# A change to a kernel

A Trainium2 kernel in raw Bass. Each change is traced through the code before it is run; then its result is given, and at the end why.

## The inputs

From the reference program:

~~~python
kernel_name = 'mk_decoder_postln_d2_seqx_r8_f0a696'
~~~

The reference program's inputs, by name, type and shape:

~~~text
x: float32 [2, 256, 256]
ctx_2048: float32 [2, 512, 256]
mask_BxS2_bk0: bool [2, 512]
L0_attn_W_qkv: float32 [768, 256]
L0_attn_W_out: float32 [256, 256]
L0_ffn_gate_w: float32 [8, 256]
L0_ffn_W: float32 [256, 256]
L0_ffn_atoms: float32 [64, 2048]
L0_ffn_expert_atom_weights: float32 [8, 64]
L0_ffn_importance: float32 [8, 2048]
L0_ffn_mask_idx: int32 [2048]
L1_attn_Wq: float32 [256, 256]
L1_attn_Wk: float32 [256, 256]
L1_attn_Wv: float32 [256, 256]
L1_attn_Wo: float32 [256, 256]
L1_xattn_Wq: float32 [256, 256]
L1_xattn_bq: float32 [256]
L1_xattn_Wkv: float32 [256, 512]
L1_xattn_bkv: float32 [512]
L1_xattn_Wp: float32 [256, 256]
L1_xattn_bp: float32 [256]
L1_ffn_w_gate: float32 [256, 64]
L1_ffn_w_shared_up: float32 [256, 128]
L1_ffn_w_shared_down: float32 [64, 256]
L1_ffn_w_up: float32 [64, 256, 64]
L1_ffn_w_down: float32 [64, 32, 256]
~~~

## The kernel

This version passes the check below. Parts that the changes do not touch are left out, as marked.

~~~python
import math
from contextlib import ExitStack
import numpy as np
import concourse.bass as bass
from concourse import mybir
from concourse.alu_op_type import AluOpType as ALU
ACT = mybir.ActivationFunctionType
AX = mybir.AxisListType
F32 = mybir.dt.float32
BF16 = mybir.dt.bfloat16
I32 = mybir.dt.int32
I16 = mybir.dt.int16
U32 = mybir.dt.uint32
U8 = mybir.dt.uint8
P = 128
B, S, D = 2, 256, 256
N = B * S
TT = N // P
DC = D // P
M = 512
MT = M // P
KT = B * MT
EPS_LN = 1e-5
EPS_LIN = 1e-9
E0, NA, NS = 8, 64, 2048
SJ = NS // P
# ... lines 27 to 38 left out
STAGES = 6
# ... lines 40 to 44 left out
def build(nc, t, out):
    with ExitStack() as ctx:
        def sb(name, shape, dt=F32):
            return ctx.enter_context(nc.sbuf_tensor(name, shape, dt))
        sems = {}
        def sem(name):
            if name not in sems:
                sems[name] = ctx.enter_context(nc.semaphore(name))
            return sems[name]
        ps = ctx.enter_context(nc.psum_tensor("ps", [P, 8 * 512], F32))
        def bank(k, n=1):
            return ps[:, 512 * k:512 * (k + n)]
        x_tok = [sb("x_even", [P, TT, D]), sb("x_odd", [P, TT, D])]
        xT = [sb("xT_even", [P, DC, N]), sb("xT_odd", [P, DC, N])]
        res = sb("res", [P, TT, D])
        stats = sb("stats", [P, TT, 6])
        meanvar = sb("meanvar", [P, TT, 2])
# ... lines 62 to 68 stand in the diff
        mask_u8 = sb("mask_u8", [P, B, M], U8)
        mask_add = sb("mask_add", [P, B, M])
        valid = sb("valid", [P, B])
        w_ffn0 = sb("w_ffn0", [P, DC, D])
        w_router0 = sb("w_router0", [P, DC, E0])
        wq1 = sb("wq1", [P, DC, D])
        wk1 = sb("wk1", [P, DC, D])
        wv1 = sb("wv1", [P, DC, D])
        wo1 = sb("wo1", [P, DC, D])
# ... lines 78 to 84 left out
        w_router1 = sb("w_router1", [P, DC, E1])
        w_su = sb("w_su", [P, DC, 2 * HS])
        w_sd = sb("w_sd", [HS, D])
        ident = sb("ident", [P, P])
        ident_b = sb("ident_b", [P, P], BF16)
        tri_b = sb("tri_b", [P, P], BF16)
        ones_b = sb("ones_b", [P, P], BF16)
        keep_state = sb("keep_state", [P, N])
        iota_row = sb("iota_row", [P, D])
# ... lines 94 to 99 stand in the diff
        head_rows = sb("head_rows", [H1, D])
        small = sb("small", [P, 2048])
        area = {"a": sb("area_a", [P, 12288]), "b": sb("area_b", [P, 14336])}
        taken = {"small": 0}
        area["small"] = small
        def carve(where, at, shape, dt=F32, rows=P):
            words = math.prod(shape) * mybir.dt.size(dt) // 4
            assert at + words <= area[where].shape[1], (where, at, shape)
            v = area[where][0:rows, at:at + words]
            if dt != F32:
                v = v.bitcast(dt)
            if len(shape) == 2:
                v = v.rearrange("p (a b) -> p a b", a=shape[0])
            if len(shape) == 3:
                v = v.rearrange("p (a b c) -> p a b c", a=shape[0], b=shape[1])
            return v
        def tiny(shape, dt=F32):
# ... lines 117 to 124 stand in the diff
        k_sum = carve("a", 7 * N, [N])
        phi_q = carve("a", 8 * N, [N])
        den = carve("a", 9 * N, [N])
        num = carve("a", 10 * N, [N])
        lin = carve("a", 11 * N, [DC, N])
        s2 = carve("a", 8 * N, [TT, M])
        p2 = carve("a", 0, [TT, M])
        pT2 = carve("a", 4 * M, [TT, MT, P])
        mx2, nb2, z2, rz2 = tiny([TT]), tiny([TT]), tiny([TT]), tiny([TT])
# ... lines 134 to 139 stand in the diff
        weighted = carve("b", 4 * NS + SJ * D, [NS], rows=E0)
        idx_col = sb("idx_col", [P, SJ], I32)
        row_id = tiny([SJ])
        mix = tiny([NA])[0:E0]
        mix_z = tiny([3])[0:E0]
        mixT = tiny([E0])[0:NA]
        vals = carve("a", 0, [2, N])
        prod = carve("a", 2 * N, [2, N])
# ... lines 148 to 162 left out
        kx = carve("a", 17 * N, [KT, D])
# ... lines 164 to 171 left out
        ivh = carve("b", 14 * N, [KT * HX, PAIR], BF16)
# ... lines 173 to 178 left out
        kam, ksc, krs = tiny([KT, HX]), tiny([KT, HX]), tiny([KT, HX])
# ... lines 180 to 184 left out
        pTx = carve("a", DC * E1 * 2 * HE + 3 * B * M, [2, KT * P], BF16)
# ... lines 186 to 203 left out
        def proj(i):
            return bank(6 + i // 2)[:, D * (i % 2):D * (i % 2) + D]
# ... lines 206 to 220 left out
            count = [0]
            def link(ins):
                count[0] += 1
                ins.then_inc(sem(name), 1)
                eng.wait_ge(sem(name), count[0])
            return link
        @block.sync
        def _(sp):
# ... lines 229 to 248 stand in the diff
            load("wq1", wq1[:], t["wq1"].rearrange(two, p=P), of="stage4")
            load("wk1", wk1[:], t["wk1"].rearrange(two, p=P), of="stage4")
            load("wv1", wv1[:], t["wv1"].rearrange(two, p=P), of="stage4")
            load("wo1", wo1[:], t["wo1"].rearrange(two, p=P), of="stage4")
            load("wqx", wqx[:], t["wqx"].rearrange(two, p=P), of="stage5")
            load("wpx", wpx[:], t["wpx"].rearrange(two, p=P), of="stage5")
            load("bqx", bqx[:], t["bqx"], of="stage5")
            load("bpx", bpx[:], t["bpx"], of="stage5")
            load("w_router1", w_router1[:], t["w_router1"].rearrange(two, p=P), of="stage6")
            load("w_su", w_su[:], t["w_su"].rearrange(two, p=P), of="stage6")
            load("w_sd", w_sd[:], t["w_sd"], of="stage6")
            if STAGES >= 6:
                sp.wait_ge(sem("qTx_ps"), HX // 2)
                load("w_up", w_up.rearrange("p c k h -> p (c k h)"), t["w_up"])
                sp.wait_ge(sem("px_ready"), TT * HX)
                sp.wait_ge(sem("ox_ps"), TT * HX)
                load("w_down", w_down, t["w_down"].rearrange("(g p) d -> p g d", p=P))
            for i in range(TT):
                sp.wait_ge(sem(f"x_ready{STAGES}"), i + 1)
                sp.dma_start(out[i * P:(i + 1) * P, :], x_tok[STAGES % 2][:, i, :]).then_inc(sem("out_done"), 16)
            sp.wait_ge(sem("out_done"), 16 * TT)
        @block.gpsimd
        def _(pool):
            link = linker(pool, "pool_chain")
            def select(buf, pattern, base, mult, op, fill):
                return pool.affine_select(out=buf, in_=buf, compare_op=op, fill=fill, base=base,
                                          pattern=pattern, channel_multiplier=mult)
            pool.iota(part_id[:], [[P, DC]], base=0, channel_multiplier=1, allow_small_or_imprecise_dtypes=True)
# ... lines 277 to 281 left out
            link(pool.iota(iota_row[:], [[1, D]], base=0, channel_multiplier=0, allow_small_or_imprecise_dtypes=True))
            pool.sem_inc(sem("first_const_ready"), 1)
# ... lines 284 to 306 left out
            pool.sem_inc(sem("const_ready"), 1)
            def linear_numerator(c):
                pool.wait_ge(sem("sums_ready"), c + 1)
                if c:
                    pool.wait_ge(sem("lin_ready"), c)
                pool.tensor_tensor(out=num, in0=phi_q, in1=kv_sum, op=ALU.mult).then_inc(sem("num_ready"), 1)
            def inverse_deviation(n, i):
                pool.wait_ge(sem("var_ready"), nth(n, i))
# ... lines 315 to 324 stand in the diff
                s = k % 2
                pool.wait_ge(sem("kr_ready"), k + 1)
                z = ks[:, s, :].rearrange("p (h d) -> p h d", h=HX)
                r = kr[:, s, :].rearrange("p (h d) -> p h d", h=HX)
                rest = kres[:, s, :].rearrange("p (h d) -> p h d", h=HX)
                part = kstack[:, s, :].rearrange("p (h w) -> p h w", h=HX)
                scale = ksc[:, k, :].unsqueeze(2).broadcast_to([P, HX, DHX])
                pool.tensor_tensor(out=z, in0=r, in1=scale, op=ALU.mult).then_inc(sem("ks_ready"), 1)
                pool.wait_ge(sem("ks_ready"), k + 1)
                if k >= 2:
                    pool.wait_ge(sem("kTx_ps"), k - 1)
                link(pool.tensor_copy(part[:, :, 0:DHX], z))
                link(pool.tensor_tensor(out=rest, in0=z, in1=part[:, :, 0:DHX], op=ALU.subtract))
                link(pool.tensor_copy(part[:, :, DHX:2 * DHX], rest))
# ... lines 339 to 344 stand in the diff
                    for k in range(KT):
                        stack_keys(k)
                if n == 5:
                    pool.wait_ge(sem("x_ready4"), TT)
                    pool.memset(qTx, 0.0).then_inc(sem("qTx_cleared"), 1)
                    pool.wait_ge(sem("in_stage5"), 4 * 16)
                    pool.wait_ge(sem("xT_ps"), nth(4, TT - 1))
                    pool.tensor_tensor(out=x_tok[0][:], in0=x_tok[0][:], in1=bpx[:].unsqueeze(1).broadcast_to([P, TT, D]),
                                       op=ALU.add).then_inc(sem("bias_added"), 1)
                    for u in range(TT * HX):
                        pool.wait_ge(sem("maxx_ready"), u + 1)
                        pool.tensor_scalar(nbx[:, u:u + 1], mxx[:, u:u + 1], -1.0, math.log(255.0),
                                           ALU.mult, ALU.add).then_inc(sem("biasx_ready"), 1)
                        if u > HX and u % HX == NORM_AT - 1:
                            inverse_deviation(5, u // HX - 1)
                for i in range(TT - 1 if n == 5 else 0, TT):
                    inverse_deviation(n, i)
                if n == 3 and STAGES > 3:
                    pool.wait_ge(sem("x_ready3"), TT)
                    pool.memset(v1, 0.0).then_inc(sem("v1_cleared"), 1)
                    pool.memset(ivh, 0.0).then_inc(sem("ivh_cleared"), 1)
# ... lines 366 to 382 stand in the diff
            for v in range(DC * B):
                c, half = divmod(v, B)
                act.wait_ge(sem("vTx_ps"), v + 1)
                act.activation(vTx[:, c, half * M:(half + 1) * M], bank(6 + v % 2), ACT.Identity,
                               bias=bvx[:, c:c + 1]).then_inc(sem("vTx_ready"), 1)
# ... lines 388 to 393 stand in the diff
                    slot = bank(4 + i % 2)[:, 0:D].rearrange("p (c t) -> p c t", c=DC)
                    act.activation(xT[n % 2][:, :, i * P:(i + 1) * P], slot, ACT.Copy).then_inc(sem(f"xT_ready{n}"), 1)
            def stage2():
                for i in range(TT):
                    act.wait_ge(sem("nb2_ready"), i + 1)
                    act.activation(p2[:, i, :], s2[:, i, :], ACT.Exp, bias=nb2[:, i:i + 1], scale=1.0 / 16,
                                   accum_out=z2[:, i:i + 1]).then_inc(sem("p2_ready"), 1)
                    if i:
# ... lines 402 to 406 left out
            def stage3():
                act.wait_ge(sem("xT_ready2"), TT)
                act.activation(x_parts[0], xT[0][:], ACT.Copy).then_inc(sem("x_high_ready"), 1)
                act.wait_ge(sem("gap0_ready"), 1)
                act.activation(exp0, gap0, ACT.Exp).then_inc(sem("exp0_ready"), 1)
                act.wait_ge(sem("gate0T_ps"), 1)
                act.activation(gate0T, bank(0)[0:E0, :], ACT.Copy).then_inc(sem("gate0T_ready"), 1)
                for j in range(SJ + 2):
                    if j < SJ:
# ... lines 416 to 424 left out
            def stage4():
# ... lines 426 to 431 left out
                for u in range(TT * H1 // HU):
# ... lines 433 to 437 left out
                    for j in range(HU):
                        a = act.activation(unit_p1(u)[:, j, 0:nk, :], s1[u % 2][:, j, 0:nk * P].rearrange("p (b k) -> p b k", b=nk),
                                           ACT.Exp, bias=nmx1[:, u % 2, j:j + 1], scale=-1.0,
                                           accum_out=z1[:, i, HU * g + j:HU * g + j + 1])
                    a.then_inc(sem("p1_ready"), 1)
            def stage5():
# ... lines 444 to 450 left out
                for u in range(TT * HX):
# ... lines 452 to 455 left out
                    act.activation(px[:, u % PX, :], sx[:, u % 3, :], ACT.Exp, bias=nbx[:, u:u + 1],
# ... lines 457 to 483 left out
            def stage6():
                act.wait_ge(sem("score1_ps"), 1)
                act.activation(score1.rearrange("p i e -> p (i e)"), bank(7)[:, 0:TT * E1], ACT.Sigmoid).then_inc(sem("score1_ready"), 1)
# ... lines 487 to 500 left out
            for n in range(1, STAGES + 1):
                if n > 1:
                    unit[n]()
                if n < STAGES:
                    to_xT(n)
        @block.tensor
        def _(pe):
            def dense(dst, lhsT, rhs, start=True, stop=True, **kw):
                for c in range(DC):
# ... lines 510 to 521 stand in the diff
            pe.wait_ge(sem("in_ctxT"), 16)
            pe.wait_ge(sem("in_keys"), 3 * 16)
            for v in range(DC * B):
                c, half = divmod(v, B)
                if v == 1:
                    pe.wait_ge(sem("mixT_ready"), 1)
                if v >= 2:
                    pe.wait_ge(sem("vTx_ready"), v - 1)
                dense(bank(6 + v % 2), lambda d: wkvx[:, d, D + c * P:D + (c + 1) * P],
                      lambda d: ctxT[:, d, half * M:(half + 1) * M]).then_inc(sem("vTx_ps"), 1)
            pe.wait_ge(sem("exp_ready"), 1)
            pe.wait_ge(sem("phi_ready"), 1)
            def keys(k):
                if k >= 2:
                    pe.wait_ge(sem("kx_out"), k - 1)
                dense(bank(k % 2)[:, 0:D], lambda d: ctxT[:, d, k * P:(k + 1) * P], lambda d: wkvx[:, d, 0:D]).then_inc(sem("kx_ps"), 1)
# ... lines 538 to 554 stand in the diff
                    if i >= 2:
                        pe.wait_ge(sem(f"xT_ready{n}"), i - 1)
                    for c in range(DC):
                        mm = pe.transpose(bank(4 + i % 2)[:, c * P:(c + 1) * P], x_tok[n % 2][:, i, c * P:(c + 1) * P], ident[:])
                    mm.then_inc(sem("xT_ps"), 1)
# ... lines 560 to 569 stand in the diff
                pe.wait_ge(sem("xT_ready1"), TT)
                for i in range(TT + 1):
                    if i < TT:
                        pe.wait_ge(sem("p2_ready"), i + 1)
                        if i >= 2:
                            pe.wait_ge(sem("pT2_ready"), i - 1)
                        for k in range(MT):
                            mm = pe.transpose(bank(4 + i % 2)[:, k * P:(k + 1) * P], p2[:, i, k * P:(k + 1) * P], ident[:])
                        mm.then_inc(sem("pT2_ps"), 1)
                    if i < NS // 512:
                        mix_atoms(i)
                    if i:
                        b = (i - 1) // (TT // B)
                        pe.wait_ge(sem("pT2_ready"), i)
                        for k in range(MT):
                            mm = pe.matmul(proj(i - 1), pT2[:, i - 1, k, :], ctx_tok[:, b * MT + k, :],
                                           start=k == 0, stop=k == MT - 1)
                        mm.then_inc(sem("proj2"), 1)
            def stage3():
# ... lines 589 to 591 left out
                for i in range(TT):
                    pe.wait_ge(sem("xT_ready2"), i + 1)
                    mm = dense(bank(0)[:, E0 * i:E0 * (i + 1)], tile_of(2, i), lambda c: w_router0[:, c, :])
                mm.then_inc(sem("logit0_ps"), 1)
                for i in range(TT):
                    dense(proj(i), tile_of(2, i), lambda c: w_ffn0[:, c, :], start=i % 2 == 0, stop=False,
                          skip_group_check=True)
                def gather(j):
                    if j >= 2:
                        pe.wait_ge(sem("prod_ready"), j - 1)
                    for c in range(DC):
                        for k, part in enumerate(x_parts):
                            pe.matmul(bank(2 if j % 2 else 1), col_hot[:, c, j:NS:SJ], part[:, c, :],
                                      start=c == 0 and k == 0, stop=c == DC - 1 and k == 2)
                def values(j):
                    if j >= 2:
                        pe.wait_ge(sem("vals_ready"), j - 1)
                    pe.matmul(bank(3 + j % 2 * 2), weighted[:, j:NS:SJ], gate0T, start=True, stop=True).then_inc(sem("vals_ps"), 1)
                def turn_keys(k):
                    pe.wait_ge(sem("kstack_ready"), k + 1)
                    if k:
                        pe.wait_ge(sem("kTx_ready"), k)
                    for c in range(HX // 2):
                        mm = pe.transpose(bank(4).bitcast(BF16)[:, c * P:(c + 1) * P], kstack[:, k % 2, c * P:(c + 1) * P], ident_b[:])
# ... lines 616 to 622 stand in the diff
                mm.then_inc(sem("gate0T_ps"), 1)
                pe.wait_ge(sem("x_parts_ready"), 1)
                gather(0)
                pe.wait_ge(sem("gate0T_ready"), 1)
                values(0)
                gather(1)
                values(1)
                for j in range(SJ):
                    pe.wait_ge(sem("prod_ready"), j + 1)
                    for i in range(TT):
                        mm = pe.matmul(proj(i), prod[:, j % 2, i * P:(i + 1) * P], row_hot[:, j, :],
                                       start=False, stop=j == SJ - 1, skip_group_check=True)
                        if j == SJ - 1:
                            mm.then_inc(sem("proj3"), 1)
                    if j < SJ - 1:
                        mm.then_inc(sem("prod_used"), 1)
                    if j + 2 < SJ:
# ... lines 640 to 643 left out
            def stage4():
                pe.wait_ge(sem("in_stage4"), 4 * 16)
                pe.wait_ge(sem("xT_ready3"), TT)
                for c in range(DC):
                    for k, w in ((0, wq1), (1, wk1)):
                        dense(bank(2 * c + k), lambda d: w[:, d, c * P:(c + 1) * P], lambda d: xT[1][:, d, :]).then_inc(sem("qk1_ps"), 1)
                for i in range(TT):
                    dense(bank(4 + i // 2)[:, D * (i % 2):D * (i % 2) + D], tile_of(3, i), lambda d: wv1[:, d, :]).then_inc(sem("v1_ps"), 1)
                for c in range(DC):
                    for k in range(KT):
# ... lines 654 to 704 left out
                def project(i):
                    pe.wait_ge(sem("att1_ready"), i + 1)
                    dense(bank(7)[:, 0:D], lambda c: attT1[:, i % 2, c, :], lambda c: wo1[:, c, :]).then_inc(sem("proj4"), 1)
# ... lines 708 to 729 left out
            def stage5():
                pe.wait_ge(sem("in_stage5"), 4 * 16)
                pe.wait_ge(sem("xT_ready4"), TT)
                for i in range(TT):
                    dense(bank(i // 2)[:, D * (i % 2):D * (i % 2) + D], tile_of(4, i), lambda d: wqx[:, d, :]).then_inc(sem("qx_ps"), 1)
# ... lines 735 to 746 left out
                pe.wait_ge(sem("kTx_ready"), KT)
# ... lines 748 to 757 left out
                def turn(u):
# ... lines 759 to 761 left out
                    for k in range(KT):
# ... lines 763 to 765 left out
                def apply(u):
# ... lines 767 to 770 left out
                    for k in range(KT):
                        mm = pe.matmul(dst, ivh[:, k * HX + h, :], pTx[:, u % 2, k * P:(k + 1) * P],
                                       start=h % 2 == 0 and k == 0, stop=h % 2 == 1 and k == KT - 1)
# ... lines 774 to 784 left out
                def project(i):
                    pe.wait_ge(sem("attx_ready"), i + 1)
                    dense(bank(6 + i % 2)[:, 0:D], lambda c: attTx[:, i % 2, c, :], lambda c: wpx[:, c, :]).then_inc(sem("proj5"), 1)
# ... lines 788 to 808 left out
            def stage6():
                pe.wait_ge(sem("in_stage6"), 3 * 16)
                for i in range(TT):
                    pe.wait_ge(sem("xT_ready5"), i + 1)
                    mm = dense(bank(7)[:, E1 * i:E1 * (i + 1)], tile_of(5, i), lambda c: w_router1[:, c, :])
                mm.then_inc(sem("score1_ps"), 1)
                def up(g):
                    if g >= 2:
                        pe.wait_ge(sem("hidden_ready"), g - 1)
                    xs = lambda c: xT[1][:, c, :]
                    rows = slice(P * g, P * (g + 1))
                    dense(bank(g % 2), lambda c: w_up[:, c, 0, rows], xs)
                    dense(bank(2 + g % 2), lambda c: w_up[:, c, 1, rows], xs).then_inc(sem("up_ps"), 1)
# ... lines 822 to 838 left out
                def down(g):
                    pe.wait_ge(sem("hidden_ready"), g + 1)
                    for i in range(TT):
                        mm = pe.matmul(proj(i), hidden[:, g % 2, i * P:(i + 1) * P], w_down[:, g, :],
                                       start=g == 0 and i % 2 == 0, stop=g == NG - 1, skip_group_check=True)
# ... lines 844 to 848 left out
                dense(bank(5), lambda c: w_su[:, c, :], lambda c: xT[1][:, c, :]).then_inc(sem("shared_ps"), 1)
# ... lines 850 to 858 left out
                for i in range(TT):
                    pe.matmul(proj(i), shared[:, i * P:(i + 1) * P], w_sd[:], start=False, stop=False, skip_group_check=True)
                down(1)
                for g in range(2, NG):
                    if g + 1 < NG:
                        up(g + 1)
                        spread_gates(g + 1)
                    down(g)
            unit = [None, None, stage2, stage3, stage4, stage5, stage6]
# ... lines 868 to 874 stand in the diff
            link = linker(dve, "dve_chain")
# ... lines 876 to 892 stand in the diff
                link(dve.tensor_reduce(valid[:], mask_add[:], AX.X, ALU.max))
                link(TS(mask_add[:], mask_add[:], -1.0, -16 * MASKED, ALU.add, ALU.mult))
            def weigh_entries():
                dve.wait_ge(sem("imp_ready"), 1)
                for k in range(NS // 512):
# ... lines 898 to 922 stand in the diff
            def norm_scale(n, i):
                dve.wait_ge(sem("rstd_ready"), nth(n, i))
                TS(x_tok[n % 2][:, i, :], res[:, i, :], meanvar[:, i, 0:1], rstd[:, i:i + 1],
                   ALU.subtract, ALU.mult).then_inc(sem(f"x_ready{n}"), 1)
            def norm(n, residual):
                for i in range(TT):
                    residual(i)
                    norm_stats(n, i)
# ... lines 931 to 933 left out
            def projected(n, i):
                dve.wait_ge(sem(f"proj{n}"), 2 * (i // 2) + 2)
            def residual1(i):
                projected(1, i)
                dve.wait_ge(sem("in_x"), 16)
                link(STT(out=res[:, i, :], in0=proj(i), scalar=16 ** -0.5, in1=x_tok[0][:, i, :], op0=ALU.mult, op1=ALU.add))
            def stage2():
                for i in range(TT):
                    dve.wait_ge(sem("s2_ps"), i + 1)
# ... lines 943 to 948 stand in the diff
                    link(TS(rz2[:, i:i + 1], rz2[:, i:i + 1], valid[:, i // (TT // B):i // (TT // B) + 1], None, ALU.mult))
            def residual2(i):
                projected(2, i)
                link(STT(out=res[:, i, :], in0=proj(i), scalar=rz2[:, i:i + 1], in1=x_tok[1][:, i, :], op0=ALU.mult, op1=ALU.add))
            def residual(n):
                def add(i):
                    projected(n, i)
                    link(TTN(out=res[:, i, :], in0=proj(i), in1=x_tok[(n - 1) % 2][:, i, :], op=ALU.add))
                return add
            def stage3():
                weigh_entries()
                dve.wait_ge(sem("logit0_ps"), 1)
                link(TS(logit0.rearrange("p i e -> p (i e)"), bank(0)[:, 0:TT * E0], -50.0, 50.0, ALU.max, ALU.min))
# ... lines 962 to 969 left out
                ids = iota_row[:, 0:E0].unsqueeze(1).broadcast_to([P, TT, E0])
                for k, hot_k in ((0, hot0), (1, hot1)):
                    link(TTN(out=hot_k, in0=idx0f[:, :, k:k + 1].broadcast_to([P, TT, E0]), in1=ids, op=ALU.is_equal))
                dve.wait_ge(sem("exp0_ready"), 1)
                link(TS(w10, exp0, 1.0, None, ALU.add))
                link(dve.reciprocal(w10, w10))
                link(TTN(out=w20, in0=w10, in1=exp0, op=ALU.mult))
                for hot_k, w in ((hot0, w10), (hot1, w20)):
                    link(TTN(out=hot_k, in0=hot_k, in1=w.unsqueeze(2).broadcast_to([P, TT, E0]), op=ALU.mult))
                TTN(out=gate0, in0=hot0, in1=hot1, op=ALU.add).then_inc(sem("gate0_ready"), 1)
                dve.wait_ge(sem("x_high_ready"), 1)
                link(TTN(out=x_rest, in0=xT[0][:], in1=x_parts[0], op=ALU.subtract))
                link(dve.tensor_copy(x_parts[1], x_rest))
                TTN(out=x_parts[2], in0=x_rest, in1=x_parts[1], op=ALU.subtract).then_inc(sem("x_parts_ready"), 1)
                def quantise(am, sc, rs):
                    link(TS(sc, am, 1.0 / 127, 1e-8, ALU.mult, ALU.max))
                    link(dve.reciprocal(rs, sc))
                def quantise_keys(k):
                    z = kx[:, k, :]
                    heads = z.rearrange("p (h d) -> p h d", h=HX)
                    dve.wait_ge(sem("kx_out"), k + 1)
                    link(TTN(out=z, in0=z, in1=bkx[:], op=ALU.add))
# ... lines 992 to 996 left out
                    link(TTN(out=r.rearrange("p (h d) -> p h d", h=HX), in0=heads,
                             in1=krs[:, k, :].unsqueeze(2).broadcast_to([P, HX, DHX]), op=ALU.mult))
                    link(TS(r, r, ROUND, ROUND, ALU.add, ALU.subtract))
                    TS(r, r, 127.0, -127.0, ALU.min, ALU.max).then_inc(sem("kr_ready"), 1)
                def quantise_values(c):
# ... lines 1002 to 1004 left out
                    link(TS(vr, vTx[:, c, :], vrs[:, c:c + 1], ROUND, ALU.mult, ALU.add))
                    link(TS(vr, vr, ROUND, 127.0, ALU.subtract, ALU.min))
                    link(TS(ivT[:, c, :], vr, -127.0, None, ALU.max))
                quantise_keys(0)
                for j in range(SJ):
# ... lines 1010 to 1012 left out
                    TTN(out=prod[:, j % 2, :], in0=bank(2 if j % 2 else 1), in1=vals[:, j % 2, :],
                        op=ALU.mult).then_inc(sem("prod_ready"), 1)
                    if j % 2 == 0 and j // 2 + 1 < KT:
# ... lines 1016 to 1018 left out
            def stage4():
                dve.wait_ge(sem("const_ready"), 1)
                link(dve.tensor_reduce(head_sel[:], head_of[:].rearrange("p g j -> p j g"), AX.X, ALU.add))
                dve.sem_inc(sem("head_sel_ready"), 1)
                link(dve.tensor_reduce(unit_sel[:], head_of[:], AX.X, ALU.add))
                link(TS(unit_sel[:], unit_sel[:], DH1 ** -0.5, None, ALU.mult))
                for c in range(DC):
                    dve.wait_ge(sem("qk1_ps"), 2 * c + 1)
                    for g in range(UC):
                        q = TS(qT1[:, c * UC + g, :], bank(2 * c), unit_sel[:, g:g + 1], None, ALU.mult)
# ... lines 1029 to 1038 left out
                def maxima(u):
# ... lines 1040 to 1043 left out
                    for j in range(HU):
                        m = dve.tensor_tensor_reduce(s1[u % 2][:, j, 0:nk * P].rearrange("p (b k) -> p b k", b=nk),
                                                     unit_s1(u)[:, 0:nk, j, :], window[:, 2 - nk:2, :], -1.0, -LOWEST,
                                                     ALU.add, ALU.min, nmx1[:, u % 2, j:j + 1])
# ... lines 1048 to 1055 left out
                def invert_z(i):
                    dve.wait_ge(sem("p1_ready"), H1 // HU * (i + 1))
                    dve.reciprocal(rz1[:, i, :], z1[:, i, :]).then_inc(sem("rz1_ready"), 1)
# ... lines 1059 to 1064 left out
                def normalise(i):
# ... lines 1066 to 1068 left out
                    TTN(out=a, in0=bank(7)[:, P:P + D], in1=a, op=ALU.mult).then_inc(sem("att1_ready"), 1)
                def add(i):
                    dve.wait_ge(sem("proj4"), i + 1)
                    TTN(out=res[:, i, :], in0=bank(7)[:, 0:D], in1=x_tok[1][:, i, :], op=ALU.add).then_inc(sem("res4_ready"), 1)
# ... lines 1073 to 1079 left out
                for c in range(DC):
                    dve.wait_ge(sem("iv_ps"), c + 1)
                    src = bank(6 + c).bitcast(BF16).rearrange("p (k g j d) -> p k g j d", k=KT, j=2, d=DHX)
                    dst = ivh.rearrange("p (k c g j) (l d) -> p k c g j l d", k=KT, c=DC, j=2, l=2)
# ... lines 1084 to 1086 left out
                for u in range(units):
# ... lines 1088 to 1099 left out
                    if i >= 0 and u % per == 5:
                        add(i)
# ... lines 1102 to 1108 left out
                add(TT - 1)
                norm_stats(4, TT - 1)
                norm_scale(4, TT - 1)
            def stage5():
                dve.wait_ge(sem("in_stage5"), 4 * 16)
                for i in range(0, TT, 2):
                    dve.wait_ge(sem("qx_ps"), i + 2)
                    TTN(out=qx[:, i:i + 2, :], in0=bank(i // 2).rearrange("p (i d) -> p i d", i=2),
                        in1=bqx[:].unsqueeze(1).broadcast_to([P, 2, D]), op=ALU.add).then_inc(sem("qx_ready"), 1)
# ... lines 1118 to 1123 left out
                link(TS(qsc_, qam_, scale / 127, 1e-8, ALU.mult, ALU.max))
                link(dve.reciprocal(qrs_, qsc_))
                link(TTN(out=heads, in0=heads, in1=qrs_.unsqueeze(2).broadcast_to([P, TT * HX, DHX]), op=ALU.mult))
                link(TS(flat, flat, scale, ROUND, ALU.mult, ALU.add))
                TS(flat, flat, ROUND, 127.0, ALU.subtract, ALU.min).then_inc(sem("q_rounded"), 1)
                dve.wait_ge(sem("q_rounded"), 1)
                stack = qstack.rearrange("p i (h w) -> p (i h) w", w=KW)
                for k in range(3):
                    q = TS(stack[:, :, k * DHX:(k + 1) * DHX], heads, -127.0, None, ALU.max)
# ... lines 1133 to 1137 left out
                def maximum(u):
# ... lines 1139 to 1141 left out
                    dve.tensor_tensor_reduce(sx[:, u % 3, :], bank(2 * (u % 2), 2), zero[:].broadcast_to([P, B * M]),
                                             qsc[:, u // HX, u % HX:u % HX + 1], LOWEST, ALU.add, ALU.max,
# ... lines 1144 to 1149 left out
                def invert_z(i):
                    dve.wait_ge(sem("px_ready"), HX * (i + 1))
                    dve.reciprocal(rzx[:, i, :], zx[:, i, :]).then_inc(sem("rzx_ready"), 1)
                def normalise(i):
                    dve.wait_ge(sem("zfx_ps"), i + 1)
                    a = attTx[:, i % 2].rearrange("p c q -> p (c q)")
                    TTN(out=a, in0=bank(6 + i % 2)[:, D:2 * D], in1=a, op=ALU.mult).then_inc(sem("attx_ready"), 1)
                def add(i):
                    dve.wait_ge(sem("proj5"), i + 1)
                    dve.wait_ge(sem("bias_added"), 1)
                    TTN(out=res[:, i, :], in0=bank(6 + i % 2)[:, 0:D], in1=x_tok[0][:, i, :], op=ALU.add).then_inc(sem("res5_ready"), 1)
# ... lines 1161 to 1164 left out
                for u in range(units):
# ... lines 1166 to 1169 left out
                    if u >= HX:
# ... lines 1171 to 1175 left out
                        if u % HX == 8:
                            add(i)
# ... lines 1178 to 1182 left out
                add(TT - 1)
                norm_stats(5, TT - 1)
                norm_scale(5, TT - 1)
            def stage6():
                dve.wait_ge(sem("score1_ready"), 1)
                ids = iota_row[:, 0:E1].unsqueeze(1).broadcast_to([P, TOPK, E1])
# ... lines 1189 to 1195 left out
                link(dve.tensor_reduce(sum1, top1[:, :, 0:TOPK], AX.X, ALU.add))
                link(dve.reciprocal(rsum1, sum1))
                for i in range(TT):
                    link(TTN(out=hot, in0=idx1f[:, i, 0:TOPK].unsqueeze(2).broadcast_to([P, TOPK, E1]), in1=ids, op=ALU.is_equal))
                    link(dve.tensor_reduce(picked[:, i, :], hot.rearrange("p k e -> p e k"), AX.X, ALU.add))
                    dve.tensor_copy(picked_b[:, i, :], picked[:, i, :]).then_inc(sem("picked_ready"), 1)
                link(TTN(out=gate1, in0=picked, in1=score1, op=ALU.mult))
                link(TTN(out=gate1, in0=gate1, in1=rsum1.unsqueeze(2).broadcast_to([P, TT, E1]), op=ALU.mult))
                dve.wait_ge(sem("count_ps"), 1)
                flat = gate1.rearrange("p i e -> p (i e)")
                STT(out=flat, in0=bank(6)[:, 0:TT * E1], scalar=float(CAP), in1=flat, op0=ALU.is_le, op1=ALU.mult).then_inc(sem("gate1_ready"), 1)
# ... lines 1207 to 1212 left out
                for g in range(NG):
                    s = g % 2
                    dve.wait_ge(sem("silu_ready"), g + 1)
                    link(TTN(out=gated[:, s, :], in0=bank(2 + s), in1=silu[:, s, :], op=ALU.mult))
# ... lines 1217 to 1219 left out
                    TTN(out=hidden[:, s, :], in0=bank(4 + s), in1=gated[:, s, :], op=ALU.mult).then_inc(sem("hidden_ready"), 1)
                    if g == 0:
                        dve.wait_ge(sem("silu_shared_ready"), 1)
                        TTN(out=shared, in0=bank(5)[0:HS, :], in1=silu_shared, op=ALU.mult).then_inc(sem("shared_ready"), 1)
            work = [None, None, stage2, stage3, stage4, stage5, stage6]
            adds = [None, residual1, residual2, residual(3), None, None, residual(6)]
            for n in range(1, STAGES + 1):
                if n > 1:
                    work[n]()
                if adds[n]:
                    norm(n, adds[n])
def _layout(a):
    def rows(v, shape):
        return np.broadcast_to(v, (P,) + shape)
# ... lines 1234 to 1241 stand in the diff
        "idx": idx, "idx_row": rows(idx, (NS,)),
        "wq1": a["L1_attn_Wq"].T, "wk1": a["L1_attn_Wk"].T, "wv1": a["L1_attn_Wv"].T, "wo1": a["L1_attn_Wo"].T,
        "wqx": a["L1_xattn_Wq"], "wkvx": a["L1_xattn_Wkv"], "wpx": a["L1_xattn_Wp"],
        "bqx": rows(a["L1_xattn_bq"], (D,)), "bkx": rows(a["L1_xattn_bkv"][0:D], (D,)),
        "bvx": a["L1_xattn_bkv"][D:2 * D].reshape(DC, P).T, "bpx": rows(a["L1_xattn_bp"], (D,)),
        "w_router1": a["L1_ffn_w_gate"], "w_su": a["L1_ffn_w_shared_up"], "w_sd": a["L1_ffn_w_shared_down"],
        "w_up": a["L1_ffn_w_up"].reshape(E1, DC, P, 2, HE).transpose(2, 1, 3, 0, 4).reshape(P, -1), "w_down": a["L1_ffn_w_down"].reshape(E1 * HE, D),
    }
def kernel(**inputs):
# ... lines 1251 to 1263 left out
    return r.results[0]["out_0_dram"].reshape(B, S, D)
~~~

## The check

Each version is built for the chip and then run in the instruction-level simulator with its race detector on. The run must end, and the outputs must be finite and agree with the reference within bounds. A version can fail by a data race, a semaphore race, a deadlock, NaN or inf, wrong values, a read of memory that it has not written, or a refusal by the build. The simulator fills memory that was never written with NaN and refuses most reads of bytes that still belong to an earlier tile.

## Change 1, to the kernel above

~~~diff
--- before.py
+++ after.py
@@ -62,7 +62,7 @@
         var_eps = sb("var_eps", [P, TT])
         rstd = sb("rstd", [P, TT])
         minus_half = sb("minus_half", [P, TT])
-        w_qkv0 = sb("w_qkv0", [P, DC, 3 * D])
+        w_qkv0 = [sb("w_qkv0_low", [P, DC, 3, P]), sb("w_qkv0_high", [P, DC, 3, P])]
         w_out0 = sb("w_out0", [P, DC, D])
         ctxT = sb("ctxT", [P, DC, B * M])
         ctx_tok = sb("ctx_tok", [P, KT, D])
@@ -94,6 +94,7 @@
         part_id = sb("part_id", [P, DC])
         window = sb("window", [P, 2, P])
         zero = sb("zero", [P, 1])
+        settled = sb("settled", [P, 1])
         head_of = sb("head_of", [P, UC, HU])
         head_sel = sb("head_sel", [P, HU])
         unit_sel = sb("unit_sel", [P, UC])
@@ -117,8 +118,8 @@
             v = carve("small", taken["small"], shape, dt)
             taken["small"] += (math.prod(shape) * mybir.dt.size(dt) + 3) // 4
             return v
-        exp_kq = carve("a", 0, [2, N])
-        relu_kq = carve("a", 2 * N, [2, N])
+        exp_kq = [carve("a", 0, [2, N]), carve("b", 16 * N, [2, N])]
+        relu_kq = [carve("a", 2 * N, [2, N]), carve("b", 18 * N, [2, N])]
         phi_k = carve("a", 4 * N, [N])
         kv = carve("a", 5 * N, [N])
         kv_sum = carve("a", 6 * N, [N])
@@ -134,6 +135,7 @@
         atoms = carve("b", 0, [NS], rows=NA)
         idx_row = carve("b", NS, [NS], I32)
         col_hot = carve("b", 2 * NS, [DC, NS], BF16)
+        col_id = carve("b", 3 * NS, [NS], BF16)
         x_parts = [carve("b", 3 * NS + k * DC * N // 2, [DC, N], BF16) for k in range(3)]
         x_rest = carve("a", 10 * N, [DC, N])
         row_hot = carve("b", 4 * NS, [SJ, D])
@@ -229,20 +231,21 @@
             def load(name, dst, src, of=None):
                 sp.dma_start(dst, src).then_inc(sem("in_" + (of or name)), 16)
             two = "(c p) n -> p c n"
-            load("xT", xT[0][:], t["xT"].rearrange(two, p=P))
-            load("w_qkv0", w_qkv0[:], t["w_qkv0"].rearrange(two, p=P))
+            load("xT", xT[0][:].rearrange("p c n -> p (c n)"), t["xT"])
+            for c in range(DC):
+                load(f"w_qkv0_{c}", w_qkv0[c][:].rearrange("p d m n -> p (d m n)"), t[f"w_qkv0_{c}"])
             load("mix", mix, t["mix"])
-            load("imp", weighted, t["imp"])
+            load("mask", mask_u8[:], t["mask"])
             load("idx_col", idx_col[:], t["idx"].rearrange("(p j) -> p j", j=SJ))
-            load("idx_row", idx_row, t["idx_row"])
-            load("mask", mask_u8[:], t["mask"])
             load("ctxT", ctxT[:], t["ctxT"].rearrange(two, p=P))
             load("wkvx", wkvx[:], t["wkvx"].rearrange(two, p=P), of="keys")
             load("bkx", bkx[:], t["bkx"], of="keys")
             load("bvx", bvx[:], t["bvx"], of="keys")
-            load("atoms", atoms, t["atoms"])
             load("x", x_tok[0][:], t["x"].rearrange("(i p) d -> p i d", p=P))
             load("w_out0", w_out0[:], t["w_out0"].rearrange(two, p=P))
+            load("imp", weighted, t["imp"])
+            load("idx_row", idx_row, t["idx_row"])
+            load("atoms", atoms, t["atoms"])
             load("ctx", ctx_tok[:], t["ctx"].rearrange("(k p) d -> p k d", p=P))
             load("w_router0", w_router0[:], t["w_router0"].rearrange(two, p=P))
             load("w_ffn0", w_ffn0[:], t["w_ffn0"].rearrange(two, p=P))
@@ -315,10 +318,11 @@
                 link(pool.tensor_scalar(var_eps[:, i:i + 1], meanvar[:, i, 1:2], EPS_LN, None, ALU.add))
                 pool.tensor_tensor(out=rstd[:, i:i + 1], in0=var_eps[:, i:i + 1], in1=minus_half[:, i:i + 1],
                                    op=ALU.pow).then_inc(sem("rstd_ready"), 1)
-            pool.wait_ge(sem("row_id_ready"), 1)
             for c in range(DC):
                 linear_numerator(c)
-                for j in range(c * SJ // DC, (c + 1) * SJ // DC):
+            def rows_of_entries():
+                pool.wait_ge(sem("row_id_ready"), 1)
+                for j in range(SJ):
                     o = pool.tensor_scalar(row_hot[:, j, :], iota_row[:], row_id[:, j:j + 1], None, ALU.is_equal)
                 o.then_inc(sem("row_hot_ready"), 1)
             def stack_keys(k):
@@ -339,6 +343,8 @@
                 pool.tensor_tensor(out=part[:, :, 2 * DHX:3 * DHX], in0=rest, in1=part[:, :, DHX:2 * DHX],
                                    op=ALU.subtract).then_inc(sem("kstack_ready"), 1)
             for n in range(1, STAGES + 1):
+                if n == 2:
+                    rows_of_entries()
                 if n == 3:
                     pool.wait_ge(sem("x_ready2"), TT)
                     link(pool.memset(kstack, 0.0))
@@ -366,17 +372,13 @@
         @block.scalar
         def _(act):
             link = linker(act, "act_chain")
-            act.wait_ge(sem("in_imp"), 16)
-            act.activation(weighted, weighted, ACT.Sigmoid).then_inc(sem("imp_ready"), 1)
             act.wait_ge(sem("mixmax_ready"), 1)
             act.activation(mix, mix, ACT.Exp, bias=mix_z[:, 0:1], accum_out=mix_z[:, 1:2]).then_inc(sem("mixexp_ready"), 1)
             for c in range(DC):
-                act.wait_ge(sem("qkv_ps"), c + 1)
-                if c:
-                    act.wait_ge(sem("phi_ready"), c)
-                for m, b in ((0, 3 * c), (1, 3 * c + 2)):
-                    act.activation(exp_kq[:, m, :], bank(b), ACT.Exp)
-                    act.activation(relu_kq[:, m, :], bank(b), ACT.Relu).then_inc(sem("exp_ready"), 1)
+                for m, b in ((0, 0), (1, 2)):
+                    act.wait_ge(sem("qkv_ps"), 3 * c + b + 1)
+                    act.activation(exp_kq[c][:, m, :], bank(3 * c + b), ACT.Exp)
+                    act.activation(relu_kq[c][:, m, :], bank(3 * c + b), ACT.Relu).then_inc(sem("exp_ready"), 1)
             act.wait_ge(sem("mixT_ps"), 1)
             act.activation(mixT, bank(7)[0:NA, 0:E0], ACT.Copy).then_inc(sem("mixT_ready"), 1)
             act.wait_ge(sem("in_keys"), 3 * 16)
@@ -388,6 +390,10 @@
             for k in range(KT):
                 act.wait_ge(sem("kx_ps"), k + 1)
                 act.activation(kx[:, k, :], bank(k % 2)[:, 0:D], ACT.Copy).then_inc(sem("kx_out"), 1)
+            act.wait_ge(sem("in_imp"), 16)
+            act.activation(weighted, weighted, ACT.Sigmoid).then_inc(sem("imp_ready"), 1)
+            act.wait_ge(sem("first_const_ready"), 1)
+            act.activation(settled[:], iota_row[:, 0:1], ACT.Exp)
             def to_xT(n):
                 for i in range(TT):
                     act.wait_ge(sem("xT_ps"), nth(n, i))
@@ -510,12 +516,10 @@
                     mm = pe.matmul(dst, lhsT(c), rhs(c), start=start and c == 0, stop=stop and c == DC - 1, **kw)
                 return mm
             pe.wait_ge(sem("in_xT"), 16)
-            pe.wait_ge(sem("in_w_qkv0"), 16)
             for c in range(DC):
+                pe.wait_ge(sem(f"in_w_qkv0_{c}"), 16)
                 for k, m in enumerate((1, 2, 0)):
-                    mm = dense(bank(3 * c + k), lambda d: w_qkv0[:, d, D * m + P * c:D * m + P * (c + 1)],
-                               lambda d: xT[0][:, d, :])
-                mm.then_inc(sem("qkv_ps"), 1)
+                    dense(bank(3 * c + k), lambda d: w_qkv0[c][:, d, m, :], lambda d: xT[0][:, d, :]).then_inc(sem("qkv_ps"), 1)
             pe.wait_ge(sem("first_const_ready"), 1)
             pe.wait_ge(sem("mix_ready"), 1)
             pe.transpose(bank(7)[0:NA, 0:E0], mix, ident[0:E0, 0:E0]).then_inc(sem("mixT_ps"), 1)
@@ -538,17 +542,21 @@
             for k in range(KT):
                 keys(k)
             pe.wait_ge(sem("vTx_ready"), DC * B)
-            pe.wait_ge(sem("lin_ready"), DC)
             pe.wait_ge(sem("in_w_out0"), 16)
-            for i in range(TT):
-                dense(proj(i), lambda c: lin[:, c, i * P:(i + 1) * P], lambda c: w_out0[:, c, :]).then_inc(sem("proj1"), 1)
+            for c in range(DC):
+                pe.wait_ge(sem("lin_ready"), c + 1)
+                for i in range(TT):
+                    mm = pe.matmul(proj(i), lin[:, c, i * P:(i + 1) * P], w_out0[:, c, :], start=c == 0 and i % 2 == 0,
+                                   stop=c == DC - 1, skip_group_check=True)
+                    if c == DC - 1:
+                        mm.then_inc(sem("proj1"), 1)
             def mix_atoms(k):
                 pe.wait_ge(sem("in_atoms"), 16)
                 pe.wait_ge(sem("nb2_ready"), k + 1)
                 pe.matmul(bank(k)[0:E0, :], mixT, atoms[:, 512 * k:512 * (k + 1)],
                           start=True, stop=True).then_inc(sem("delta_ps"), 1)
-            def transpose_x(n):
-                for i in range(TT):
+            def transpose_x(n, tiles=range(TT)):
+                for i in tiles:
                     pe.wait_ge(sem(f"x_ready{n}"), i + 1)
                     if n == 3 and i == 0:
                         pe.wait_ge(sem("kTx_ready"), KT)
@@ -560,10 +568,12 @@
             def tile_of(n, i):
                 return lambda c: xT[n % 2][:, c, i * P:(i + 1) * P]
             def stage2():
-                pe.wait_ge(sem("in_ctxT"), 16)
+                pe.wait_ge(sem("kx_out"), KT)
+                transpose_x(1, [0, 1])
                 for i in range(TT):
                     b = i // (TT // B)
-                    pe.wait_ge(sem("kx_out"), KT)
+                    if 1 <= i < TT - 1:
+                        transpose_x(1, [i + 1])
                     pe.wait_ge(sem("xT_ready1"), i + 1)
                     dense(bank(i), tile_of(1, i), lambda c: ctxT[:, c, b * M:(b + 1) * M]).then_inc(sem("s2_ps"), 1)
                 pe.wait_ge(sem("in_ctx"), 16)
@@ -616,7 +626,7 @@
                     mm.then_inc(sem("kTx_ps"), 1)
                 pe.wait_ge(sem("col_hot_ready"), DC)
                 pe.wait_ge(sem("weighted_ready"), NS // 512)
-                pe.wait_ge(sem("row_hot_ready"), DC)
+                pe.wait_ge(sem("row_hot_ready"), 1)
                 pe.wait_ge(sem("gate0_ready"), 1)
                 for i in range(TT):
                     mm = pe.transpose(bank(0)[0:E0, i * P:(i + 1) * P], gate0[:, i, :], ident[:])
@@ -868,7 +878,7 @@
             for n in range(1, STAGES + 1):
                 if n > 1:
                     unit[n]()
-                if n < STAGES:
+                if 1 < n < STAGES:
                     transpose_x(n)
         @block.vector
         def _(dve):
@@ -876,17 +886,19 @@
             TS, TTN, STT = dve.tensor_scalar, dve.tensor_tensor, dve.scalar_tensor_tensor
             dve.wait_ge(sem("in_mix"), 16)
             dve.tensor_reduce(mix_z[:, 0:1], mix, AX.X, ALU.max, negate=True).then_inc(sem("mixmax_ready"), 1)
+            dve.wait_ge(sem("mixexp_ready"), 1)
+            link(dve.reciprocal(mix_z[:, 2:3], mix_z[:, 1:2]))
+            TS(mix, mix, mix_z[:, 2:3], None, ALU.mult).then_inc(sem("mix_ready"), 1)
             dve.wait_ge(sem("in_idx_col"), 16)
             link(TS(idx_col[:], idx_col[:], D.bit_length() - 1, None, ALU.logical_shift_right))
             dve.tensor_copy(row_id, idx_col[:]).then_inc(sem("row_id_ready"), 1)
-            dve.wait_ge(sem("mixexp_ready"), 1)
-            link(dve.reciprocal(mix_z[:, 2:3], mix_z[:, 1:2]))
-            TS(mix, mix, mix_z[:, 2:3], None, ALU.mult).then_inc(sem("mix_ready"), 1)
-            dve.wait_ge(sem("first_const_ready"), 1)
-            dve.wait_ge(sem("in_idx_row"), 16)
-            link(TS(idx_row, idx_row, D - 1, None, ALU.bitwise_and))
-            for c in range(DC):
-                TS(col_hot[:, c, :], idx_row, part_id[:, c:c + 1], None, ALU.is_equal).then_inc(sem("col_hot_ready"), 1)
+            def columns_of_entries():
+                dve.wait_ge(sem("first_const_ready"), 1)
+                dve.wait_ge(sem("in_idx_row"), 16)
+                link(TS(idx_row, idx_row, D - 1, None, ALU.bitwise_and))
+                link(dve.tensor_copy(col_id, idx_row))
+                for c in range(DC):
+                    TS(col_hot[:, c, :], col_id, part_id[:, c:c + 1], None, ALU.is_equal).then_inc(sem("col_hot_ready"), 1)
             def mask_rows():
                 dve.wait_ge(sem("in_mask"), 16)
                 link(TS(mask_add[:], mask_u8[:], 1.0, None, ALU.min))
@@ -898,25 +910,27 @@
                     dve.wait_ge(sem("delta_ps"), k + 1)
                     w = weighted[:, 512 * k:512 * (k + 1)]
                     TTN(out=w, in0=bank(k)[0:E0, :], in1=w, op=ALU.mult).then_inc(sem("weighted_ready"), 1)
+            mask_rows()
+            dve.wait_ge(sem("first_const_ready"), 1)
             for c in range(DC):
                 dve.wait_ge(sem("exp_ready"), 2 * c + 1)
-                link(STT(out=phi_k, in0=exp_kq[:, 0, :], scalar=1.0, in1=relu_kq[:, 0, :], op0=ALU.min, op1=ALU.add))
+                link(STT(out=phi_k, in0=exp_kq[c][:, 0, :], scalar=1.0, in1=relu_kq[c][:, 0, :], op0=ALU.min, op1=ALU.add))
+                dve.wait_ge(sem("qkv_ps"), 3 * c + 2)
                 link(TTN(out=kv, in0=phi_k, in1=bank(3 * c + 1), op=ALU.mult))
                 if c:
                     dve.wait_ge(sem("num_ready"), c)
                 dve.tensor_tensor_scan(kv_sum, keep_state[:], kv, 0.0, ALU.mult, ALU.add)
                 link(dve.tensor_tensor_scan(k_sum, keep_state[:], phi_k, 0.0, ALU.mult, ALU.add))
                 dve.wait_ge(sem("exp_ready"), 2 * c + 2)
-                STT(out=phi_q, in0=exp_kq[:, 1, :], scalar=1.0, in1=relu_kq[:, 1, :], op0=ALU.min,
+                STT(out=phi_q, in0=exp_kq[c][:, 1, :], scalar=1.0, in1=relu_kq[c][:, 1, :], op0=ALU.min,
                     op1=ALU.add).then_inc(sem("phi_ready"), 1)
                 dve.wait_ge(sem("phi_ready"), c + 1)
-                dve.sem_inc(sem("sums_ready"), 1)
                 link(TTN(out=den, in0=phi_q, in1=k_sum, op=ALU.mult))
-                link(TS(den, den, EPS_LIN, None, ALU.add))
+                TS(den, den, EPS_LIN, None, ALU.add).then_inc(sem("sums_ready"), 1)
+                dve.wait_ge(sem("sums_ready"), c + 1)
                 link(dve.reciprocal(den, den))
                 dve.wait_ge(sem("num_ready"), c + 1)
                 TTN(out=lin[:, c, :], in0=num, in1=den, op=ALU.mult).then_inc(sem("lin_ready"), 1)
-            mask_rows()
             def norm_stats(n, i):
                 link(dve.bn_stats(stats[:, i, :], res[:, i, :]))
                 dve.bn_aggr(meanvar[:, i, :], stats[:, i, :]).then_inc(sem("var_ready"), 1)
@@ -943,6 +957,7 @@
                     link(dve.tensor_tensor_reduce(s2[:, i, :], bank(i), mask_add[:, i // (TT // B), :], 1.0, LOWEST,
                                                   ALU.add, ALU.max, mx2[:, i:i + 1]))
                     TS(nb2[:, i:i + 1], mx2[:, i:i + 1], -1.0 / 16, None, ALU.mult).then_inc(sem("nb2_ready"), 1)
+                columns_of_entries()
                 for i in range(TT):
                     dve.wait_ge(sem("p2_ready"), i + 1)
                     link(dve.reciprocal(rz2[:, i:i + 1], z2[:, i:i + 1]))
@@ -1234,8 +1249,10 @@
     x = a["x"].reshape(N, D)
     ctx = a["ctx_2048"].reshape(B * M, D)
     idx = a["L0_ffn_mask_idx"]
+    w_qkv0 = a["L0_attn_W_qkv"].reshape(3, DC, P, DC, P).transpose(1, 4, 3, 0, 2).reshape(DC, P, -1)
     return {
-        "x": x, "xT": x.T, "w_qkv0": a["L0_attn_W_qkv"].T, "w_out0": a["L0_attn_W_out"].T,
+        "x": x, "xT": x.T.reshape(DC, P, N).transpose(1, 0, 2).reshape(P, -1), "w_qkv0_0": w_qkv0[0], "w_qkv0_1": w_qkv0[1],
+        "w_out0": a["L0_attn_W_out"].T,
         "ctx": ctx, "ctxT": ctx.T, "mask": rows(a["mask_BxS2_bk0"], (B, M)),
         "w_router0": a["L0_ffn_gate_w"].T, "w_ffn0": a["L0_ffn_W"].T, "atoms": a["L0_ffn_atoms"],
         "mix": a["L0_ffn_expert_atom_weights"], "imp": a["L0_ffn_importance"],
~~~

### Trace

1. Diff, hunk by hunk.
- `w_qkv0` becomes two buffers `[P, DC, 3, P]`; `settled` `[P, 1]` is added.
- `exp_kq`, `relu_kq` become lists whose second halves sit in area b; `col_id` is carved at b 3*NS.
- Loads: flat `xT`, two `w_qkv0_{c}`, a new order with `imp`, `idx_row`, `atoms` later.
- Pool: `row_hot` moves to `rows_of_entries()` at n == 2, with a single increment.
- ACT: the sigmoid of `weighted` moves after the `kx` copies; `qkv_ps` waits become per bank; the `phi_ready` wait goes; an Exp into `settled` is added.
- PE: `qkv_ps` counts every bank; proj1 is split by c; `transpose_x(1)` is interleaved into stage2; the `row_hot_ready` target becomes 1.
- DVE: the mix work and `mask_rows` move earlier; column one-hots move to stage2 through `col_id`; `sums_ready` moves onto the `den` add.
- `_layout`: new host layouts.

2. Weight layout. The old element was W.T[d*128+p, 256*m+128*c+n]. `reshape(3, DC, P, DC, P)` names (m, c, n, d, p), and `transpose(1, 4, 3, 0, 2)` gives (c, p, d, m, n). Each row is d, m, n, which matches `"p d m n -> p (d m n)"` with 768 values. `xT` goes from (c, p, n) to (p, c, n), 1024 values per row, as its tile. Each lhsT `w_qkv0[c][:, d, m, :]` is 128x128 and selects the same columns as before.

3. Are the weights loaded under the awaited name? `load(f"w_qkv0_{c}", ...)` increments `in_w_qkv0_{c}` by 16, and PE waits for 16 on that name inside the c loop. The `in_xT` wait stays.

4. Counts on `qkv_ps`. PE gives 1, 2, 3 for banks 0, 1, 2 and 4, 5, 6 for banks 3, 4, 5. ACT waits `3 * c + b + 1`: 1 for bank 0, 3 for bank 2, 4 for bank 3, 6 for bank 5. DVE waits `3 * c + 2`: 2 for bank 1, 5 for bank 4. Each wait names the bank about to be read, and PE's concurrent writes go to other banks.

5. Does dropping `act.wait_ge(sem("phi_ready"), c)` let ACT overwrite live data? The c = 1 halves are at b words 8192..9216 and 9216..10240, while c = 0 stays at a 0..2048. No slot is reused, so that hazard is gone.

6. What else lives at b 8192..10240? `row_hot` is 8192..12288 and `weighted` starts at 12288. `row_hot` is now written at n == 2, after Pool's n == 1 pass waited on `var_ready` for all TT tiles. Those increments follow `lin_ready`, `proj1` and the residual, so DVE has finished reading both second halves. Left-out carves cannot be checked directly; however, the old prelude already filled this range with `row_hot` and kept it until stage3, so a buffer live across that period would have clashed before.

7. `col_id`: 2048 bf16 values are 1024 words, b 6144..7168, after `col_hot` 4096..6144. It overlaps `x_parts[0]` and `x_parts[1]`. ACT writes `x_parts[0]` after `act.wait_ge(sem("xT_ready2"), TT)`, which needs `x_ready2`, issued by DVE after the stage2 one-hots on its strict FIFO and after many linked operations. DVE itself writes `x_parts[1]` later still. The values 0..255 are exact in bf16, so the equality with `part_id` is unchanged. The copy is linked after the mask AND, and the two reads follow the link.

8. `idx_row` and `part_id` keep their waits inside `columns_of_entries` (`first_const_ready`, `in_idx_row`). `col_hot_ready` still reaches DC = 2 before PE's gather. Stage2's PE work does not wait on `col_hot`, so there is no cycle.

9. `sums_ready`. Pool reads `phi_q` and `kv_sum` once it sees c + 1. The `kv_sum` scan is unlinked, but a linked `k_sum` scan, the awaited `phi_ready` and a linked `den` product follow it on the FIFO before the incrementing add. DVE waits `sums_ready` before the reciprocal, so `den` is not stale. At c = 1 the write of `kv_sum` is preceded by `num_ready` >= 1, and Pool's second `num` by `lin_ready` >= 1. Could Pool and DVE wait on each other? DVE posts `sums_ready` without needing `num_ready` c + 1, so no.

10. proj1. c = 0: i = 0 starts bank 6, clearing its bits; i = 1 has no start and overwrites columns 256..511, whose bits are clear. i = 2 and 3 do likewise in bank 7. c = 1 accumulates in all four and increments `proj1` to 4. The Trainium skill's PSUM page permits just this: `first_mm` only on the first matmul in the bank, with disjoint columns. DVE waits 2 for bank 6 and 4 for bank 7, when PE no longer writes the bank being read. Earlier users of banks 6 and 7 are closed by `vTx_ready` DC*B and `mixT_ready`.

11. Key matmuls write banks 0 and 1. PE holds `exp_ready` >= 1, so ACT has read bank 0, and `phi_ready` >= 1, so DVE has read bank 1. With the new counts `exp_ready` 1 is still the first Relu.

12. Interleaved transposes. Before the loop, tiles 0 and 1 go to banks 4 and 5. At i = 0 PE waits `xT_ready1` 1 and fills bank 0. At i = 1 tile 2 goes to bank 4 after `xT_ready1` >= 1; at i = 2 tile 3 goes to bank 5 after >= 2; at i = 3 no tile remains and the wait is 4. `xT_ps` therefore counts 1..4 in tile order, as `nth(1, i)` expects. `if 1 < n < STAGES` drops the old call, so nothing is doubled. Of PE, DVE's `norm(1)` needs only `proj1`, issued before stage2, so no cycle forms. Banks 0 and 1 are freed by `kx_out` KT; banks 2 to 5 had their prelude readers finish before `lin_ready` 2.

13. The removed stage2 wait on `in_ctxT` is covered by PE's earlier `pe.wait_ge(sem("in_ctxT"), 16)` before the value matmuls.

14. Row one-hots. The last of 16 operations increments `row_hot_ready` once; PE now waits 1. Pool waits `row_id_ready` first.

15. ACT additions. `weighted` is awaited through `in_imp`, and DVE awaits `imp_ready` in `weigh_entries`. ACT reaches that sigmoid after finite waits on PE's keys. `settled` reads `iota_row` column 0 after `first_const_ready`, set after the linked iota; it is exp(0), finite, and unread in the printed lines.

16. DVE's early moves. `mask_rows` waits `in_mask` and touches only mask buffers and `valid`. The mix block waits `mixexp_ready`, which ACT posts after `mixmax_ready`, already issued. `first_const_ready` still precedes the `keep_state` scans. Space grows by one tiny column.

17. Weighing. No fault follows. The riskiest new access is ACT's write into b 8192..10240, later reused by `row_hot`; Pool's n == 1 wait on `var_ready` closes it. The split accumulation in shared banks is the next risk, closed by `start=c == 0 and i % 2 == 0`. The remaining doubt is in left-out carves and host code. The forecast is a pass.

Verdict before the run: it passes the check (chance of passing: 88 in 100).

### Result

The version passed the check. It also gave the right result on a Trainium2 chip.

## Why change 1 passed

A near version failed with a data race:

~~~text
RaceCondition: Single-core race (core 0)
READ(keep_state) without proper synchronization with prior op WRITE(keep_state) which is Pool instruction #8, but this READ is only synchronized with Pool instructions through #4.
Prior Instruction I-99 :  PL Memset out=[dt.float32@keep_state_set:[[512, 128], [1, 512]]] mode=Const constant=1065353216 
[cut]
~~~

From that version to this one:

~~~diff
--- before.py
+++ after.py
@@ -912,4 +912,5 @@
                     TTN(out=w, in0=bank(k)[0:E0, :], in1=w, op=ALU.mult).then_inc(sem("weighted_ready"), 1)
             mask_rows()
+            dve.wait_ge(sem("first_const_ready"), 1)
             for c in range(DC):
                 dve.wait_ge(sem("exp_ready"), 2 * c + 1)
~~~

The easiest place to break was the DVE read of `keep_state` in the prelude scans. Before the change, DVE waited on `first_const_ready` in straight-line code ahead of the scan loop, for the column one-hots. The change moves that code into `columns_of_entries()`, called in stage2 after `nb2`, so its `dve.wait_ge(sem("first_const_ready"), 1)` now comes after the scans.

The line after `mask_rows()`, `dve.wait_ge(sem("first_const_ready"), 1)`, restores the order before `dve.tensor_tensor_scan(kv_sum, keep_state[:], ...)`. Without just that line, the near version's message names a READ of `keep_state` against a Pool Memset, Pool instruction #8, with the reader ordered only through #4. Which of the two scans read it is not stated; likely the first.

No other wait before the c = 0 scans supplies the order; the c = 1 scans also follow `num_ready`, which Pool posts after its constants. `exp_ready` and `qkv_ps` come from ACT and PE, and PE waits on `first_const_ready` only after its `qkv_ps` matmuls. The rule is in the skill pages: engines run in parallel and only semaphores order them. The memset's own line is left out; that it precedes `pool.sem_inc(sem("first_const_ready"), 1)` follows from the two runs. The near version on a chip: not run.

The trace in hindsight. Step 16 decided it: "`first_const_ready` still precedes the `keep_state` scans". It did not note that the former wait had moved into stage2 and that a new line replaces it; step 1 omitted that line, and step 17 ranked the `exp_kq`/`row_hot` overlap and the split accumulation as the main risks instead. Step 16 also rested on the unprinted place of the `keep_state` memset, which the two runs settle. 

Step 6 rested partly on left-out carves, and step 17 left host code in doubt. The simulator pass closes these for the check, and the correct chip result shows this version also works there.

To carry over. When a block holding a semaphore wait is moved later on an engine's queue, list every read between its old and new place that relied on that wait, and find the line that now orders each one, here the `keep_state` scans.
